# A change to a kernel

A Trainium2 kernel in raw Bass for eight cores. Each change is traced through the code before it is run; then its result is given, and at the end why.

## The inputs

From the reference program:

~~~python
kernel_name = 'mk_recurrent_d1_jaxref_2048_9c1908'
def setup_inputs(seed: int = 0):
    np.random.seed(seed)
    _w = jnp.asarray
    def _L0_attn_setup():
        import jax, jax.numpy as jnp
        import numpy as np
        B, T, FEATS, HEAD = (2, 2048, 2048, 16)
        DIM_HEAD = FEATS // HEAD
        EPS = float(jnp.finfo(jnp.float32).eps)
        def _rms_norm(u, g):
            return u * jax.lax.rsqrt(jnp.mean(u * u, axis=-1, keepdims=True) + EPS) * g
        key = jax.random.key(seed)
        kx, kw = jax.random.split(key)
        x = jax.random.normal(kx, (B, T, FEATS), dtype=jnp.float32)
        W = jax.random.normal(kw, (FEATS, FEATS), dtype=jnp.float32) / np.sqrt(FEATS)
        g1 = jnp.ones((DIM_HEAD,), dtype=jnp.float32)
        g2 = jnp.ones((DIM_HEAD,), dtype=jnp.float32)
        g3 = jnp.ones((DIM_HEAD,), dtype=jnp.float32)
        return {'x': x, 'W': W, 'g1': g1, 'g2': g2, 'g3': g3}
    _L0_attn_in = _L0_attn_setup()
    def _L0_ffn_setup():
        import jax, jax.numpy as jnp
        import numpy as np
        HIDDEN = 2048
        INTER = 8192
        B, S = (4, 1024)
        def _qmatmul(x, w_int8, scale):
            y = jnp.einsum('bsh,ho->bso', x, w_int8.astype(x.dtype))
            return y * scale
        key = jax.random.key(seed)
        ks = jax.random.split(key, 7)
        x = jax.random.normal(ks[0], (B, S, HIDDEN), dtype=jnp.float32)
        w_gate = jax.random.randint(ks[1], (HIDDEN, INTER), -128, 128, dtype=jnp.int32).astype(jnp.int8)
        w_up = jax.random.randint(ks[2], (HIDDEN, INTER), -128, 128, dtype=jnp.int32).astype(jnp.int8)
        w_down = jax.random.randint(ks[3], (INTER, HIDDEN), -128, 128, dtype=jnp.int32).astype(jnp.int8)
        s_gate = jax.random.uniform(ks[4], (INTER,), dtype=jnp.float32) * 0.02 + 0.001
        s_up = jax.random.uniform(ks[5], (INTER,), dtype=jnp.float32) * 0.02 + 0.001
        s_down = jax.random.uniform(ks[6], (HIDDEN,), dtype=jnp.float32) * 0.02 + 0.001
        return {'x': x, 'w_gate': w_gate, 'w_up': w_up, 'w_down': w_down, 's_gate': s_gate, 's_up': s_up, 's_down': s_down}
    _L0_ffn_in = _L0_ffn_setup()
    _d = {
        "L0_attn_x": _L0_attn_in["x"],
        "L0_attn_W": _L0_attn_in["W"],
        "L0_attn_g1": _L0_attn_in["g1"],
        "L0_attn_g2": _L0_attn_in["g2"],
        "L0_attn_g3": _L0_attn_in["g3"],
        "L0_ffn_w_gate": _L0_ffn_in["w_gate"],
        "L0_ffn_w_up": _L0_ffn_in["w_up"],
        "L0_ffn_w_down": _L0_ffn_in["w_down"],
        "L0_ffn_s_gate": _L0_ffn_in["s_gate"],
        "L0_ffn_s_up": _L0_ffn_in["s_up"],
        "L0_ffn_s_down": _L0_ffn_in["s_down"],
    }
    _x0 = _d["L0_attn_x"]
    _d["L0_attn_x"] = jax.random.normal(jax.random.fold_in(jax.random.key(seed), 1), (4, 2048, 2048), dtype=_x0.dtype)
    del _x0
    return _d
~~~

## The kernel

This version passes the check below. Parts that the changes do not touch are left out, as marked.

~~~python
import numpy as np
import ml_dtypes
import concourse.bass as bass
import concourse.mybir as mybir
from concourse.bass_utils import run_bass_kernel_spmd
from contextlib import ExitStack
F32 = mybir.dt.float32
BF16 = mybir.dt.bfloat16
I8 = mybir.dt.int8
AF = mybir.ActivationFunctionType
AX = mybir.AxisListType
ALU = mybir.AluOpType
KB = 1024
NTB = 16
NH = 16
NT = 2048
NC = 2048
ITOT = 8192
SEMAPHORES = (
    "ident_in", "small_in", "consts_set", "gq_set",
    "x_in0", "x_in1", "x_in2", "x_in3", "x_hi0", "x_hi1", "x_hi2", "x_hi3", "xT_in0", "xT_in1",
    "first_in0", "first_in1", "first_in2", "first_gate", "first_up", "first_tanh", "first_gated", "first_fused",
    "ln_part", "ln_mean", "ln_set", "ln_rstd", "xn_half", "xn_set", "xn_turned", "xnT_set", "xnT_copied",
    "w_done", "w_sq", "w_red", "w_rs", "rn_set",
    "shift_max", "shift_set",
    "rnT_in0", "rnT_in1", "rnTq_set", "att_done", "exp_done",
    "cs_done", "cs_kept", "cs_copied", "s_all", "rs_set", "sel_set", "f_high", "f_set", "f_turned", "frow_set", "f_spread", "fbc_set", "z_set", "y_done", "y_set",
    "early_gate", "early_up", "early_tanh", "early_gated", "early_fused",
    "s_done", "s_staged", "s_out0", "s_out1",
    "sd_in", "gu_done", "silu_set", "fuse_set",
    "dn_group", "dn_done", "dn_scaled", "dn_silu", "dn_gated", "dn_out",
)
def build():
    nc = bass.Bass("TRN2", target_bir_lowering=False)
    x_in = nc.dram_tensor("x_in", [NT, NC], F32, kind="ExternalInput")
    wt_in = nc.dram_tensor("wt_in", [NC, NC], F32, kind="ExternalInput")
    ws_in = nc.dram_tensor("ws_in", [NC, NC], F32, kind="ExternalInput")
    g1_in = nc.dram_tensor("g1_in", [128, 1], F32, kind="ExternalInput")
    g2_in = nc.dram_tensor("g2_in", [128, 1], F32, kind="ExternalInput")
    g3_in = nc.dram_tensor("g3_in", [128, 1], F32, kind="ExternalInput")
    wgu_in = nc.dram_tensor("wgu_in", [64, 128, 2, 16, 128], I8, kind="ExternalInput")
    wd_in = nc.dram_tensor("wd_in", [64, 128, 4, 512], I8, kind="ExternalInput")
    sg_in = nc.dram_tensor("sg_in", [128, 64], F32, kind="ExternalInput")
    su_in = nc.dram_tensor("su_in", [128, 64], F32, kind="ExternalInput")
    sd_in = nc.dram_tensor("sd_in", [1, NC], F32, kind="ExternalInput")
    id_in = nc.dram_tensor("id_in", [128, 128], BF16, kind="ExternalInput")
    out_hbm = nc.dram_tensor("out", [1024, NC], F32, kind="ExternalOutput")
    s_dram = nc.dram_tensor("s_dram", [1024, NC], BF16, kind="Internal")
    base = (nc.sbuf_base + 31) & ~31
    def sb(name, shape, dtype, off):
        return nc.alloc_sbuf_tensor_at(name, shape, dtype, offset=base + off)
    xnT_lo = sb("xnT_lo", [128, 16, 1024], BF16, 0)
    rn = sb("rn", [128, 16, 2048], BF16, 32 * KB)
    whT = sb("whT", [128, 16, 2048], BF16, 96 * KB)
    E = sb("E", [128, 24, 1024], BF16, 96 * KB)
    fuse_a = sb("fuse_a", [128, 4, 1024], BF16, 192 * KB)
    fuse_b = sb("fuse_b", [128, 2, 1024], BF16, 202 * KB + 864)
    XS = sb("XS", [128, 2560], BF16, 202 * KB + 864)
    fuse_c = sb("fuse_c", [128, 2, 1024], BF16, 156 * KB)
    fuse_d = sb("fuse_d", [128, 56, 1024], BF16, 32 * KB)
    fuse_e = sb("fuse_e", [128, 1024], BF16, 150 * KB)
    wgu_first = [sb(f"wgu_first{i}", [128, 2, 16, 128], BF16, o * KB)
                 for i, o in enumerate((80, 88, 72))]
    wgu = [sb(f"wgu{i}", [128, 2, 16, 128], BF16, 160 * KB + i * 8 * KB) for i in range(4)]
    wdb = [sb(f"wdb{i}", [128, 4, 512], BF16, 160 * KB + i * 4 * KB) for i in range(8)]
    silu_t = [sb(f"silu_t{i}", [128, 512], F32, 144 * KB + 2 * KB * i) for i in range(2)]
    sd_bc = sb("sd_bc", [128, 2048], F32, 0)
    xr_t = [sb(f"xr_t{i}", [128, 512], F32, 8 * KB + i * 2 * KB) for i in range(4)]
    s_sb = [sb(f"s_sb{i}", [128, 512], BF16, 16 * KB + i * KB) for i in range(4)]
    dsc = [sb(f"dsc{i}", [128, 512], F32, 20 * KB + i * 2 * KB) for i in range(2)]
    dsl = [sb(f"dsl{i}", [128, 512], F32, 24 * KB + i * 2 * KB) for i in range(2)]
    outs_t = [sb(f"outs_t{i}", [128, 512], F32, o * KB) for i, o in enumerate((28, 30, 144, 146))]
    x_t = [sb(f"x_t{i}", [128, 2048], F32, o)
           for i, o in enumerate((160 * KB, 168 * KB, 192 * KB, 32 * KB))]
    xn_t = [sb(f"xn_t{i}", [128, 2048], BF16, 176 * KB + i * 4 * KB) for i in range(2)]
    xnT_t = [sb(f"xnT_t{i}", [128, 16, 128], BF16, 184 * KB + i * 4 * KB) for i in range(2)]
    rnT = [sb(f"rnT{i}", [128, 16, 128], BF16, 160 * KB + i * 4 * KB) for i in range(2)]
    rnTq = [sb(f"rnTq{i}", [128, 16, 128], BF16, 168 * KB + i * 4 * KB) for i in range(2)]
    f_bc = sb("f_bc", [128, 1024], F32, 144 * KB)
    sel = sb("sel", [16, 8, 128], BF16, 148 * KB)
    early_e = sb("early_e", [128, 512], F32, 152 * KB)
    early_g = sb("early_g", [128, 512], F32, 154 * KB)
    ws = [sb(f"ws{i}", [128, 2048], BF16, o * KB) for i, o in enumerate(
        (160, 164, 168, 172, 128, 132, 136, 140, 104))]
    w_sq = [sb(f"w_sq{i}", [128, 512], F32, 203 * KB + i * 2 * KB) for i in range(2)]
    s_stage = [sb(f"s_stage{i}", [128, 2048], BF16, 96 * KB + i * 4 * KB) for i in range(2)]
    sml = 200 * KB
    gv = sb("gv", [128, 4], F32, sml + 64)
    ln_part = [sb(f"ln_part{i}", [128, 4, 6], F32, sml + 640 + 128 * i) for i in range(2)]
    ln_mv = [sb(f"ln_mv{i}", [128, 2], F32, sml + 96 + 32 * i) for i in range(2)]
    ln_sb = [sb(f"ln_sb{i}", [128, 2], F32, sml + 160 + 448 * i) for i in range(2)]
    S1 = [sb(f"S1_{i}", [128, 16], F32, sml + 192 + 64 * i) for i in range(2)]
    S2 = [sb(f"S2_{i}", [128, 16], F32, sml + 320 + 64 * i) for i in range(2)]
    Sc = sb("Sc", [128, 16], F32, sml + 448)
    rS = [sb(f"rS{i}", [128, 16], F32, sml + o) for i, o in enumerate((512, 2432))]
    f_hl = sb("f_hl", [128, 16], BF16, sml + 2304)
    shift = sb("shift", [128, 2], F32, sml + 576)
    ones_c = sb("ones_c", [128, 1], BF16, sml)
    eps = sb("eps", [128, 2], F32, sml + 32)
    rmsS = [sb(f"rmsS{i}", [128, 4], F32, sml + 896 + 32 * i) for i in range(2)]
    rsv = [sb(f"rsv{i}", [128, 8], F32, sml + 960 + 32 * i) for i in range(2)]
    sgv = sb("sgv", [128, 64], F32, sml + 1024)
    suv = sb("suv", [128, 64], F32, sml + 1280)
    ident = sb("ident", [128, 128], BF16, sml + 1536)
    gr1 = sb("gr1", [128, 128], F32, sml + 1792)
    hsg = sb("hsg", [128, 16], F32, sml + 2816)
    hgu = sb("hgu", [128, 16], F32, sml + 2560)
    frow = sb("frow", [16, 128], BF16, sml + 1792)
    gr2 = sb("gr2", [128, 128], F32, sml + 2304)
    with ExitStack() as ctx:
        PS = ctx.enter_context(nc.psum_tensor("PS", [128, 4096], F32))
        sem = {n: ctx.enter_context(nc.semaphore(n)) for n in SEMAPHORES}
        x_ld = [sem["x_in0"], sem["x_in1"], sem["x_in2"], sem["x_in3"]]
        x_hi = [sem["x_hi0"], sem["x_hi1"], sem["x_hi2"], sem["x_hi3"]]
        xT_ld = [sem["xT_in0"], sem["xT_in1"]]
        wt_ld = [ctx.enter_context(nc.semaphore(f"wt_in{i}")) for i in range(8)]
        ws_ld = [ctx.enter_context(nc.semaphore(f"ws_in{i}")) for i in range(16)]
        wgu_ld = [ctx.enter_context(nc.semaphore(f"wgu_in{i}")) for i in range(4)]
        wd_ld = [ctx.enter_context(nc.semaphore(f"wd_in{i}")) for i in range(8)]
        xr_ld = [ctx.enter_context(nc.semaphore(f"xr_in{i}")) for i in range(4)]
        sb_ld = [ctx.enter_context(nc.semaphore(f"sb_in{i}")) for i in range(4)]
        o_st = [ctx.enter_context(nc.semaphore(f"out_st{i}")) for i in range(4)]
        rnT_ld = [sem["rnT_in0"], sem["rnT_in1"]]
        s_st = [sem["s_out0"], sem["s_out1"]]
        block = ctx.enter_context(nc.Block())
        UNITS = ([(tb, q) for q in range(4) for tb in range(4)]
                 + [(tb, q) for tb in range(4, 14) for q in range(4)]
                 + [(14, 0), (14, 1), (15, 0), (15, 1), (14, 2), (14, 3), (15, 2), (15, 3)])
        def unit_bank(i):
            return 512 * ((i + 2) % 6)
        def x_place(tb):
            return tb if tb < 4 else tb % 2
        def x_landed(tb):
            return 16 if tb < 4 else 16 * ((tb - 4) // 2 + 2)
        def last_unit(tb):
            return max(i for i, (tile, q) in enumerate(UNITS) if tile == tb)
        def turn_bank(tb, grp):
            return (2 + 4 * (tb == 1) + grp) % 8
        SLOTS = 24
        def row_block(row):
            return (row + 8) % 16
        def slot_of(s):
            if s < 16:
                return 8 + s // 2, 8 * (s % 2)
            return s - 16, 0
        def column_blocks(s):
            rb, first = slot_of(s)
            if not first:
                return (0, 4)
            return (12, 8) if rb < 12 else (12,)
        def e_slot(h, row):
            return (16 * h + row) % 24
        def first_bank(b, up):
            return 512 * ((6, 0, 4)[b] + up)
        EARLY = 19
        Y_SLOT = (8, 9, 10, 11, 12, 13, 14, 15, 16, 17, 19, 20, 22, 23)
        FILL = (1, 1, 3, 1, 3, 3, 3, 3, 2, 2, 2, 2, 1, 1, 1, 1, 1, 1, 0, 0, 0, 0, 0, 0)
        FILL_0 = (8,) * 2 + (3, 3, 2) * 4 + (2,) * 4 + (1,) * 4 + (2,) * 2
        SUMS = {17: (8, 9, 10, 11), 18: (0, 1), 19: (2,), 20: (3, 4), 21: (5,), 22: (6, 7)}
        def unit_in(h):
            return h + 1
        def U(e):
            return (1, 3, 5)[e] if e < 3 else e + 3
        LATE = EARLY + 3
        def wgu_place(blk):
            return 2 + blk % 2 if blk < 11 else blk % 4
        def wgu_loads(blk):
            return sum(wgu_place(b) == wgu_place(blk) for b in range(blk + 1))
        def fuse_at(blk):
            if blk < 4:
                return fuse_a[:, blk, :]
            if blk < 6:
                return fuse_c[:, blk - 4, :]
            if blk == 10:
                return fuse_e[:, :]
            if blk == 63:
                return fuse_b[:, 0, :]
            return fuse_d[:, {6: 5, 7: 7, 8: 1, 9: 3, 11: 0, 12: 2, 13: 4, 14: 6}.get(blk, blk - 7), :]
        def early_bank(e):
            return 512 * {0: 6, 17: 0}.get(e, 4)
        def late_bank(u):
            return 1024 * ((u - LATE) % 4)
        def down_bank(rt):
            return 512 * ((rt + 4) % 8)
        WS_ORDER = tuple(range(2, 15)) + (1, 15, 0)
        def ws_half(fc, half):
            if fc == 1:
                return fuse_b[:, half, :]
            if 2 <= fc < 7 or fc == 15:
                return rn[:, 2 * min(fc, 7) + half, 1024:2048]
            return ws[fc - 7 if fc else 8][:, 1024 * half:1024 * (half + 1)]
        @block.tensor
        def pe(t):
            t.wait_ge(sem["ident_in"], 16)
            def turn_xn(tb, grp):
# ... lines 196 to 202 left out
                for kk in range(4):
                    k = grp * 4 + kk
                    mm = t.matmul(
                        PS[:, ofs + kk * 128:ofs + (kk + 1) * 128],
                        xn_t[tb % 2][:, 128 * k:128 * (k + 1)], ident[:, :],
                        start=True, stop=True)
                mm.then_inc(sem["xn_turned"], 1)
# ... lines 210 to 276 left out
            def y_matmul(h, m):
                row, n = divmod(m, 2)
                if n == 0:
                    t.wait_ge(sem["z_set"], 16 * h + row + 1)
                if m == 0:
                    t.wait_ge(sem["fbc_set"], h + 1)
                mm = t.matmul(PS[:, 3072 + 512 * n:3584 + 512 * n],
                              rn[:, h, 128 * row_block(row):128 * (row_block(row) + 1)],
                              E[:, e_slot(h, row), 512 * n:512 * (n + 1)],
                              start=(row == 0), stop=(row == 15))
                if m == 31:
                    mm.then_inc(sem["y_done"], 1)
            def early_matmul(e, m):
# ... lines 290 to 304 left out
                elif m == 16:
                    if 2 <= e <= 16:
                        t.wait_ge(sem["frow_set"], e - 1)
                    elif e == 18:
                        t.wait_ge(sem["frow_set"], NH)
                mm = t.matmul(PS[:, pofs:pofs + 512], wgu[wgu_place(blk)][:, up, k, :],
                              xnT_lo[:, k, 512 * half:512 * (half + 1)],
                              start=(k == 0), stop=(k == 15))
# ... lines 313 to 316 left out
            def y_row(h, row):
                for n in range(2):
                    y_matmul(h, 2 * row + n)
            def turn_f(h):
                t.wait_ge(sem["f_set"], h + 1)
                t.wait_ge(sem["early_fused"], h + 2)
                t.matmul(PS[0:16, 2560:2688], f_hl[:, :], ident[:, :],
                         start=True, stop=True).then_inc(sem["f_turned"], 1)
            def spread_f(h):
                t.wait_ge(sem["frow_set"], h + 1)
                if h >= 1:
                    t.wait_ge(sem["y_set"], h)
                else:
                    t.wait_ge(sem["sel_set"], 1)
                for jb in range(8):
                    mm = t.matmul(PS[:, 3072 + 128 * jb:3072 + 128 * (jb + 1)], sel[:, jb, :],
                                  frow[:, :], start=True, stop=True)
                mm.then_inc(sem["f_spread"], 1)
# ... lines 335 to 407 left out
                        if 2 <= fc <= 11:
                            y_row(NH - 1, 4 + fc)
                        t.wait_ge(ws_ld[fc], 32)
                    lhsT = rn[:, fc, 128 * tb:128 * (tb + 1)]
                    for n in range(4):
                        mm = t.matmul(
                            PS[:, pofs + 512 * n:pofs + 512 * (n + 1)],
                            lhsT, ws_half(fc, n // 2)[:, 512 * (n % 2):512 * (n % 2 + 1)],
                            start=(fc == WS_ORDER[0]), stop=(fc == 0))
                    if fc == 0:
                        mm.then_inc(sem["s_done"], 1)
            for u in range(LATE, 128):
                blk, half = divmod(u, 2)
                pg = late_bank(u)
                w = wgu[wgu_place(blk)]
                if half == 0:
                    t.wait_ge(wgu_ld[wgu_place(blk)], 16 * wgu_loads(blk))
                if u == LATE:
                    t.wait_ge(sem["s_staged"], 7)
                elif u == LATE + 2:
                    t.wait_ge(sem["s_staged"], 8)
                elif u >= LATE + 4:
                    t.wait_ge(sem["fuse_set"], u - LATE - 3)
                for k in range(16):
                    t.matmul(PS[:, pg:pg + 512], w[:, 0, k, :],
                             xnT_lo[:, k, 512 * half:512 * (half + 1)],
                             start=(k == 0), stop=(k == 15))
                for k in range(16):
                    mm = t.matmul(PS[:, pg + 512:pg + 1024], w[:, 1, k, :],
                                  xnT_lo[:, k, 512 * half:512 * (half + 1)],
                                  start=(k == 0), stop=(k == 15))
                mm.then_inc(sem["gu_done"], 1)
            for oc in range(4):
                for q in range(12):
                    grp = 16 * oc + q
                    t.wait_ge(wd_ld[grp % 8], 16 * (grp // 8 + 1))
                    for rt in range(8):
                        if grp == 0:
                            t.wait_ge(sem["fuse_set"], 125 - LATE + rt // 2)
                        elif q == 0:
                            t.wait_ge(sem["dn_scaled"], 8 * (oc - 1) + rt + 1)
                        for u in range(4):
                            mm = t.matmul(PS[:, down_bank(rt):down_bank(rt) + 512],
                                          fuse_at(4 * q + u)[:, 128 * rt:128 * (rt + 1)],
                                          wdb[grp % 8][:, u, :],
                                          start=(q == 0 and u == 0), stop=False)
                        if rt == 7:
                            mm.then_inc(sem["dn_group"], 1)
                for rt in range(8):
                    for q in range(12, 16):
                        grp = 16 * oc + q
                        if rt == 0:
                            t.wait_ge(wd_ld[grp % 8], 16 * (grp // 8 + 1))
                            if grp == 15:
                                t.wait_ge(sem["fuse_set"], 128 - LATE)
                        for u in range(4):
                            mm = t.matmul(PS[:, down_bank(rt):down_bank(rt) + 512],
                                          fuse_at(4 * q + u)[:, 128 * rt:128 * (rt + 1)],
                                          wdb[grp % 8][:, u, :],
                                          start=False, stop=(q == 15 and u == 3))
                        if q == 15:
                            mm.then_inc(sem["dn_done"], 1)
                        elif rt == 7:
                            mm.then_inc(sem["dn_group"], 1)
        @block.vector
        def dve(v):
            def gains():
                v.wait_ge(sem["small_in"], 112)
                v.tensor_mul(gv[:, 2:3], gv[:, 0:1], gv[:, 1:2]).then_inc(sem["gq_set"], 1)
                v.wait_ge(sem["gq_set"], 1)
                v.tensor_scalar_mul(gv[:, 2:3], gv[:, 2:3], 0.08838834764831843).then_inc(sem["gq_set"], 1)
                v.tensor_mul(gr1[:, :], gr1[:, :], gr2[:, :]).then_inc(sem["shift_max"], 1)
                v.wait_ge(sem["shift_max"], 1)
                v.tensor_scalar_mul(gr2[:, :], gr1[:, :], -1.0).then_inc(sem["shift_max"], 1)
                v.wait_ge(sem["shift_max"], 2)
                v.tensor_tensor(gr1[:, :], gr1[:, :], gr2[:, :], ALU.max).then_inc(sem["shift_max"], 1)
                v.wait_ge(sem["shift_max"], 3)
                v.reduce_max(shift[:, 0:1], gr1[:, :], axis=AX.X).then_inc(sem["shift_max"], 1)
                v.wait_ge(sem["shift_max"], 4)
                v.tensor_scalar(shift[:, 0:1], shift[:, 0:1], -(128.0 ** 0.5), 64.0,
                                ALU.mult, ALU.add).then_inc(sem["shift_set"], 1)
                v.wait_ge(sem["shift_set"], 1)
                v.tensor_scalar_min(shift[:, 1:2], shift[:, 0:1], 0.0).then_inc(sem["shift_set"], 1)
                v.tensor_scalar_mul(hsg[:, :], sgv[:, 0:16], 0.5).then_inc(sem["gq_set"], 1)
                v.wait_ge(sem["gq_set"], 3)
                v.tensor_mul(hgu[:, :], hsg[:, :], suv[:, 0:16]).then_inc(sem["gq_set"], 1)
            def stats(tb):
                for c in range(4):
                    if c == 0:
                        v.wait_ge(x_ld[x_place(tb)], x_landed(tb))
                    elif tb < 4 and c == 2:
                        v.wait_ge(x_hi[tb], 16)
                    v.bn_stats(ln_part[tb % 2][:, c, :],
                               x_t[x_place(tb)][:, 512 * c:512 * (c + 1)]).then_inc(sem["ln_part"], 1)
                v.wait_ge(sem["ln_part"], 4 * tb + 4)
                if tb >= 2:
                    v.wait_ge(sem["xn_set"], tb - 1)
                v.bn_aggr(ln_mv[tb % 2][:, :], ln_part[tb % 2][:, :, :]).then_inc(sem["ln_mean"], 1)
                v.wait_ge(sem["ln_mean"], tb + 1)
                v.tensor_scalar_mul(ln_mv[tb % 2][:, 0:1], ln_mv[tb % 2][:, 0:1],
                                    -1.0).then_inc(sem["ln_set"], 1)
            def copy_xnT(tb, grp):
                ofs = 512 * turn_bank(tb, grp)
                v.wait_ge(sem["xn_turned"], 4 * tb + grp + 1)
                v.tensor_copy(xnT_lo[:, 4 * grp:4 * (grp + 1), 128 * tb:128 * (tb + 1)],
                              PS[:, ofs:ofs + 512]).then_inc(sem["xnT_set"], 1)
            def first_gate(b):
                ofs = first_bank(b, 0)
                v.wait_ge(sem["first_tanh"], b + 1)
                if b:
                    v.wait_ge(sem["first_fused"], b)
                v.scalar_tensor_tensor(
                    w_sq[1][:, :], w_sq[0][:, :], 1.0, PS[:, ofs:ofs + 512],
                    ALU.add, ALU.mult).then_inc(sem["first_gated"], 1)
            def first_product(b):
                ofs = first_bank(b, 1)
                v.wait_ge(sem["first_gated"], b + 1)
                v.wait_ge(sem["first_up"], b + 1)
                v.scalar_tensor_tensor(
                    fuse_at(b)[:, 0:512], PS[:, ofs:ofs + 512],
                    hgu[:, b:b + 1], w_sq[1][:, :],
                    ALU.mult, ALU.mult).then_inc(sem["first_fused"], 1)
            def sums(i):
                v.wait_ge(sem["w_sq"], i + 1)
                v.reduce_sum(rmsS[i % 2][:, :],
                             bass.AP(w_sq[i % 2], 0, [[512, 128], [128, 4], [1, 128]]),
                             axis=AX.X).then_inc(sem["w_red"], 1)
            def norm(i):
                tb, q = UNITS[i]
                v.wait_ge(sem["w_rs"], 2 * i + 2)
                v.tensor_tensor(
                    bass.AP(rn, 4 * q * 2048 + tb * 128, [[32768, 128], [2048, 4], [1, 128]]),
                    bass.AP(PS, unit_bank(i), [[4096, 128], [128, 4], [1, 128]]),
                    bass.AP(rsv[i % 2], 0, [[8, 128], [1, 4], [0, 128]]),
                    ALU.mult).then_inc(sem["rn_set"], 1)
            for tb in range(2):
# ... lines 544 to 558 left out
            def turned_and_scaled(h):
                v.wait_ge(rnT_ld[h % 2], 16 * (h // 2 + 1))
                v.tensor_scalar_mul(rnTq[h % 2][:, :, :], rnT[h % 2][:, :, :],
                                    gv[:, 2:3]).then_inc(sem["rnTq_set"], 1)
            def row_sums(h):
                v.wait_ge(sem["exp_done"], SLOTS * (h + 1))
# ... lines 565 to 576 left out
            def rows_of_f(h):
                v.wait_ge(sem["f_turned"], h + 1)
                if h >= 1:
                    v.wait_ge(sem["f_spread"], h)
                v.tensor_copy(frow[:, :], PS[0:16, 2560:2688]).then_inc(sem["frow_set"], 1)
            def keep_f(h):
                v.wait_ge(sem["f_spread"], h + 1)
                if h >= 1:
                    v.wait_ge(sem["z_set"], 16 * h)
                v.tensor_copy(f_bc[:, :], PS[:, 3072:4096]).then_inc(sem["fbc_set"], 1)
            def scale_row(h, row):
                if row == 0:
                    v.wait_ge(sem["fbc_set"], h + 1)
                rb = row_block(row)
                v.scalar_tensor_tensor(
                    E[:, e_slot(h, row), :], f_bc[:, :], rS[h % 2][:, rb:rb + 1],
                    E[:, e_slot(h, row), :], ALU.add, ALU.mult).then_inc(sem["z_set"], 1)
            def result(h):
                v.wait_ge(sem["y_done"], h + 1)
                v.tensor_scalar_mul(rn[:, h, 0:1024], PS[:, 3072:4096],
                                    gv[:, 3:4]).then_inc(sem["y_set"], 1)
            def early_gate(e):
                pofs = early_bank(e)
                v.wait_ge(sem["early_tanh"], e + 1)
                if e >= 1:
                    v.wait_ge(sem["early_fused"], e)
                v.scalar_tensor_tensor(
                    early_g[:, :], early_e[:, :], 1.0, PS[:, pofs:pofs + 512],
                    ALU.add, ALU.mult).then_inc(sem["early_gated"], 1)
            def early_product(e):
                blk, half = divmod(U(e), 2)
                pofs = early_bank(e) + 512
                v.wait_ge(sem["early_gated"], e + 1)
                v.wait_ge(sem["early_up"], e + 1)
                v.scalar_tensor_tensor(
                    fuse_at(blk)[:, 512 * half:512 * (half + 1)], PS[:, pofs:pofs + 512],
                    hgu[:, blk:blk + 1], early_g[:, :],
                    ALU.mult, ALU.mult).then_inc(sem["early_fused"], 1)
# ... lines 615 to 622 left out
            norm(63)
            v.tensor_tensor(sel[:, :, :], bass.AP(ident, 0, [[128, 16], [1, 8], [0, 128]]),
                            bass.AP(ident, 8, [[128, 16], [1, 8], [0, 128]]),
                            ALU.add).then_inc(sem["sel_set"], 1)
            for h in range(NH):
# ... lines 628 to 665 left out
                scale_row(NH - 1, row)
            for e in (17, 18):
                early_gate(e)
                early_product(e)
                for row in range(6 * (e - 17) + 2, 6 * (e - 16) + 2):
                    scale_row(NH - 1, row)
            for row in range(14, 16):
                scale_row(NH - 1, row)
            result(NH - 1)
            for tb in range(8):
                v.wait_ge(sem["s_done"], tb + 1)
                if tb >= 2:
                    v.wait_ge(s_st[tb % 2], 16 * (tb // 2))
                v.tensor_copy(s_stage[tb % 2][:, :],
                              PS[:, (tb % 2) * 2048:(tb % 2) * 2048 + 2048]).then_inc(sem["s_staged"], 1)
            for u in range(LATE, 128):
                blk, half = divmod(u, 2)
                pu = late_bank(u) + 512
                v.wait_ge(sem["gu_done"], u - LATE + 1)
                v.wait_ge(sem["silu_set"], u - LATE + 1)
                if u == 78:
                    v.wait_ge(s_st[0], 64)
                    v.wait_ge(s_st[1], 64)
                v.scalar_tensor_tensor(
                    fuse_at(blk)[:, 512 * half:512 * (half + 1)], PS[:, pu:pu + 512],
                    suv[:, blk:blk + 1], silu_t[u % 2][:, :],
                    ALU.mult, ALU.mult).then_inc(sem["fuse_set"], 1)
            v.wait_ge(sem["sd_in"], 16)
            def span(i):
                return (0, 512) if i < 31 else (256 * (i - 31), 256 * (i - 30))
            def scale_bank(i):
                oc, rt = divmod(min(i, 31), 8)
                a, b = span(i)
                v.wait_ge(sem["dn_done"], min(i, 31) + 1)
                if i >= 2:
                    v.wait_ge(sem["dn_out"], i - 1)
                v.tensor_tensor(dsc[i % 2][:, a:b], PS[:, down_bank(rt) + a:down_bank(rt) + b],
                                sd_bc[:, 512 * oc + a:512 * oc + b],
                                ALU.mult).then_inc(sem["dn_scaled"], 1)
            def gate_and_add(i):
                t4 = min(i, 31) % 4
                a, b = span(i)
                v.wait_ge(sem["dn_silu"], i + 1)
                v.wait_ge(sb_ld[t4], 16 * (min(i, 31) // 4 + 1))
                v.tensor_tensor(dsc[i % 2][:, a:b], dsl[i % 2][:, a:b], s_sb[t4][:, a:b],
                                ALU.mult).then_inc(sem["dn_gated"], 1)
                v.wait_ge(xr_ld[t4], 16 * (min(i, 31) // 4 + 1))
                if i >= 4:
                    v.wait_ge(o_st[t4], 16 * (min(i, 31) // 4))
                v.wait_ge(sem["dn_gated"], i + 1)
                v.tensor_tensor(outs_t[t4][:, a:b], dsc[i % 2][:, a:b], xr_t[t4][:, a:b],
                                ALU.add).then_inc(sem["dn_out"], 1)
            scale_bank(0)
            for i in range(33):
                if i == 31:
                    scale_bank(32)
                elif i < 30 and i % 8 != 7:
                    scale_bank(i + 1)
                gate_and_add(i)
                if i == 30 or i < 30 and i % 8 == 7:
                    scale_bank(i + 1)
        @block.scalar
        def act(s):
            s.dma_start(out=ident[:, :], in_=id_in.ap()).then_inc(sem["ident_in"], 16)
            for tb in range(4):
                s.dma_start(out=x_t[tb][:, 1024:2048],
                            in_=x_in[128 * tb:128 * (tb + 1), 1024:2048]).then_inc(x_hi[tb], 16)
            s.dma_start(out=gv[:, 0:1], in_=g1_in.ap()).then_inc(sem["small_in"], 16)
            s.dma_start(out=gv[:, 1:2], in_=g2_in.ap()).then_inc(sem["small_in"], 16)
            s.dma_start(out=gv[:, 3:4], in_=g3_in.ap()).then_inc(sem["small_in"], 16)
            s.dma_start(out=gr1[:, :], in_=bass.AP(g1_in, 0, [[0, 128], [1, 128]])).then_inc(sem["small_in"], 16)
            s.dma_start(out=gr2[:, :], in_=bass.AP(g2_in, 0, [[0, 128], [1, 128]])).then_inc(sem["small_in"], 16)
            s.dma_start(out=sgv[:, :], in_=sg_in.ap()).then_inc(sem["small_in"], 16)
            s.dma_start(out=suv[:, :], in_=su_in.ap()).then_inc(sem["small_in"], 16)
            s.wait_ge(sem["consts_set"], 3)
            s.activation(rsv[0][:, 4:5], eps[:, 0:1], AF.Ln, bias=0.0, scale=1.0)
            def normalize(tb):
                mv, sc = ln_mv[tb % 2], ln_sb[tb % 2]
                s.wait_ge(sem["ln_set"], tb + 1)
                s.activation(sc[:, 0:1], mv[:, 1:2], AF.Ln, bias=eps[:, 0:1],
                             scale=1.0).then_inc(sem["ln_rstd"], 1)
                s.wait_ge(sem["ln_rstd"], 3 * tb + 1)
                s.activation(sc[:, 0:1], sc[:, 0:1], AF.Exp, bias=0.0,
                             scale=-0.5).then_inc(sem["ln_rstd"], 1)
                s.wait_ge(sem["ln_rstd"], 3 * tb + 2)
                s.activation(sc[:, 1:2], mv[:, 0:1], AF.Identity, bias=0.0,
                             scale=sc[:, 0:1]).then_inc(sem["ln_rstd"], 1)
                s.wait_ge(sem["ln_rstd"], 3 * tb + 3)
                if 2 <= tb < 6:
                    s.wait_ge(sem["xn_turned"], 4 * (tb - 1))
                elif tb >= 6:
                    s.wait_ge(xT_ld[tb % 2], 16 * ((tb - 6) // 2 + 1))
                if tb in (1, 3):
                    s.activation(xn_t[tb % 2][:, 0:1024], x_t[tb][:, 0:1024], AF.Identity,
                                 bias=sc[:, 1:2], scale=sc[:, 0:1]).then_inc(sem["xn_half"], 1)
                    s.activation(xn_t[tb % 2][:, 1024:2048], x_t[tb][:, 1024:2048], AF.Identity,
                                 bias=sc[:, 1:2], scale=sc[:, 0:1]).then_inc(sem["xn_set"], 1)
                else:
                    s.activation(xn_t[tb % 2][:, :], x_t[x_place(tb)][:, :], AF.Identity,
                                 bias=sc[:, 1:2], scale=sc[:, 0:1]).then_inc(sem["xn_set"], 1)
            def root(i):
                s.wait_ge(sem["w_red"], i + 1)
                if i >= 2:
                    s.wait_ge(sem["rn_set"], i - 1)
                s.activation(rsv[i % 2][:, 0:4], rmsS[i % 2][:, :], AF.Ln, bias=eps[:, 1:2],
                             scale=1.0).then_inc(sem["w_rs"], 1)
                s.wait_ge(sem["w_rs"], 2 * i + 1)
                s.activation(rsv[i % 2][:, 0:4], rsv[i % 2][:, 0:4], AF.Exp, bias=0.0,
                             scale=-0.5).then_inc(sem["w_rs"], 1)
            def copy_xnT(tb, grp):
                ofs = 512 * turn_bank(tb, grp)
                s.wait_ge(sem["xn_turned"], 4 * tb + grp + 1)
                s.copy(xnT_lo[:, 4 * grp:4 * (grp + 1), 128 * tb:128 * (tb + 1)],
                       PS[:, ofs:ofs + 512]).then_inc(sem["xnT_copied"], 1)
            for tb in range(2):
                normalize(tb)
            for grp in range(2, 4):
                copy_xnT(1, grp)
            for tb in range(2, 4):
                normalize(tb)
            for grp in range(2):
                copy_xnT(3, grp)
            s.wait_ge(sem["gq_set"], 4)
            for b in range(3):
                ofs = first_bank(b, 0)
                s.wait_ge(sem["first_gate"], b + 1)
                if b:
                    s.wait_ge(sem["first_gated"], b)
                s.activation(w_sq[0][:, :], PS[:, ofs:ofs + 512], AF.Tanh, bias=0.0,
                             scale=hsg[:, b:b + 1]).then_inc(sem["first_tanh"], 1)
            for i in range(64):
                pofs = unit_bank(i)
                s.wait_ge(sem["w_done"], i + 1)
                if i >= 2:
                    s.wait_ge(sem["w_red"], i - 1)
                else:
                    s.wait_ge(sem["first_fused"], 3)
                s.activation(w_sq[i % 2][:, :], PS[:, pofs:pofs + 512], AF.Square,
                             bias=0.0, scale=128.0 ** -0.5).then_inc(sem["w_sq"], 1)
                if i >= 1:
                    root(i - 1)
# ... lines 807 to 809 left out
            def early_tanh(e):
                blk, pofs = U(e) // 2, early_bank(e)
                s.wait_ge(sem["early_gate"], e + 1)
                if e >= 1:
                    s.wait_ge(sem["early_gated"], e)
                s.activation(early_e[:, :], PS[:, pofs:pofs + 512], AF.Tanh, bias=0.0,
                             scale=hsg[:, blk:blk + 1]).then_inc(sem["early_tanh"], 1)
# ... lines 817 to 842 left out
            for u in range(LATE, 128):
# ... lines 844 to 848 left out
                s.activation(silu_t[u % 2][:, :], PS[:, pg:pg + 512], AF.Silu,
                             bias=0.0, scale=sgv[:, blk:blk + 1]).then_inc(sem["silu_set"], 1)
            for i in range(33):
                a, b = (0, 512) if i < 31 else (256 * (i - 31), 256 * (i - 30))
# ... lines 853 to 858 left out
        def sp_queue(y):
            def load_x(tb):
                y.dma_start(out=x_t[x_place(tb)][:, :],
                            in_=x_in[128 * tb:128 * (tb + 1), :]).then_inc(x_ld[x_place(tb)], 16)
# ... lines 863 to 880 left out
            def turn(h):
                y.dma_start_transpose(
                    out=rnT[h % 2][:, :, :], in_=rn[:, h, :]).then_inc(rnT_ld[h % 2], 16)
# ... lines 884 to 895 left out
            y.dma_start(out=sd_bc[:, :],
                        in_=bass.AP(sd_in, 0, [[0, 128], [1, 2048]])).then_inc(sem["sd_in"], 16)
            def load_x_and_s(i):
                oc, rt = divmod(i, 8)
                y.dma_start(out=xr_t[i % 4][:, :],
                            in_=x_in[128 * rt:128 * (rt + 1),
                                     512 * oc:512 * (oc + 1)]).then_inc(xr_ld[i % 4], 16)
                y.dma_start(out=s_sb[i % 4][:, :],
                            in_=s_dram[128 * rt:128 * (rt + 1),
                                       512 * oc:512 * (oc + 1)]).then_inc(sb_ld[i % 4], 16)
# ... lines 906 to 918 left out
        def pool(g):
# ... lines 920 to 923 left out
            g.dma_start(out=wgu_first[0][:, :, :, :],
                        in_=wgu_in[0, :, :, :, :]).then_inc(sem["first_in0"], 16)
            g.wait_ge(x_hi[1], 16)
            g.dma_start(out=wgu_first[1][:, :, :, :],
                        in_=wgu_in[1, :, :, :, :]).then_inc(sem["first_in1"], 16)
            g.dma_start(out=wgu_first[2][:, :, :, :],
                        in_=wgu_in[2, :, :, :, :]).then_inc(sem["first_in2"], 16)
            g.wait_ge(x_hi[2], 16)
            for i in range(8):
# ... lines 933 to 935 left out
                g.dma_start(out=whT[:, 8 * kh:8 * kh + 8, 512 * q:512 * (q + 1)],
                            in_=wt_in[1024 * kh:1024 * (kh + 1),
                                      512 * q:512 * (q + 1)].rearrange(
                                "(k p) c -> p k c", k=8)).then_inc(wt_ld[i], 16)
            def load_wgu(blk):
                if blk >= 2:
                    g.wait_ge(wgu_ld[wgu_place(blk)], 16 * (wgu_loads(blk) - 1))
                g.dma_start(out=wgu[wgu_place(blk)][:, :, :, :],
                            in_=wgu_in[blk, :, :, :, :]).then_inc(wgu_ld[wgu_place(blk)], 16)
            def load_ws(fc):
                for half in range(2):
                    g.dma_start(out=ws_half(fc, half),
                                in_=ws_in[128 * fc:128 * (fc + 1),
                                          1024 * half:1024 * (half + 1)]).then_inc(ws_ld[fc], 16)
            g.wait_ge(xT_ld[1], 96)
# ... lines 951 to 955 left out
            for i in range(7):
                g.wait_ge(sem["early_up"], 2 * i + 1 if i else 2)
                load_wgu(i + 3)
                g.wait_ge(sem["y_set"], 2 * i + 2)
                if i >= 2:
                    load_ws(i)
            g.wait_ge(sem["early_up"], 15)
            load_wgu(10)
            g.wait_ge(sem["att_done"], SLOTS * (NH - 1))
            load_ws(7)
            load_ws(9)
            g.wait_ge(sem["early_up"], 17)
            load_wgu(11)
            g.wait_ge(sem["att_done"], SLOTS * NH)
            load_ws(8)
            load_ws(10)
            g.wait_ge(sem["cs_done"], NH)
            load_ws(1)
            g.wait_ge(sem["y_done"], NH - 1)
            for fc in range(11, 15):
                load_ws(fc)
            g.wait_ge(sem["y_done"], NH)
            load_ws(15)
            load_ws(0)
            g.wait_ge(sem["s_done"], 8)
            for blk in range(12, 64):
                if blk >= 15:
                    g.wait_ge(sem["gu_done"], 2 * (blk - 14))
                load_wgu(blk)
            for grp in range(64):
                if grp < 8:
                    g.wait_ge(sem["gu_done"], 2 * (50 + grp // 2))
                else:
                    seen = grp - 7
                    g.wait_ge(sem["dn_group"], seen - seen // 16)
                    if seen % 16 == 0:
                        g.wait_ge(sem["dn_done"], seen // 2)
                    g.wait_ge(wd_ld[grp % 8], 16 * (grp // 8))
                g.dma_start(out=wdb[grp % 8][:, :, :],
                            in_=wd_in[grp, :, :, :]).then_inc(wd_ld[grp % 8], 16)
    return nc
_NC_CACHE = {}
def _get_nc():
    if "nc" not in _NC_CACHE:
        _NC_CACHE["nc"] = build()
    return _NC_CACHE["nc"]
def kernel(L0_attn_x, L0_attn_W, L0_attn_g1, L0_attn_g2, L0_attn_g3,
           L0_ffn_w_gate, L0_ffn_w_up, L0_ffn_w_down,
           L0_ffn_s_gate, L0_ffn_s_up, L0_ffn_s_down):
    x = np.ascontiguousarray(np.asarray(L0_attn_x, dtype=np.float32))
    W = np.ascontiguousarray(np.asarray(L0_attn_W, dtype=np.float32))
    g1 = np.asarray(L0_attn_g1, np.float32).reshape(128, 1)
    g2 = np.asarray(L0_attn_g2, np.float32).reshape(128, 1)
    g3 = np.asarray(L0_attn_g3, np.float32).reshape(128, 1)
    wg = np.asarray(L0_ffn_w_gate, np.int8)
    wu = np.asarray(L0_ffn_w_up, np.int8)
    wd = np.asarray(L0_ffn_w_down, np.int8)
    sg = np.asarray(L0_ffn_s_gate, np.float32)
    su = np.asarray(L0_ffn_s_up, np.float32)
    sd = np.asarray(L0_ffn_s_down, np.float32).reshape(1, 2048)
    wt = np.ascontiguousarray(W.T)
    wgu = np.ascontiguousarray(
        np.stack([wg, wu]).reshape(2, 16, 128, 64, 128).transpose(3, 2, 0, 1, 4))
    wd4 = np.ascontiguousarray(
        wd.reshape(16, 4, 128, 4, 512).transpose(3, 0, 2, 1, 4).reshape(64, 128, 4, 512))
    sgv = np.ascontiguousarray(sg.reshape(64, 128).T)
    suv = np.ascontiguousarray(su.reshape(64, 128).T)
    ident = np.eye(128).astype(ml_dtypes.bfloat16)
    common = {
        "wt_in": wt, "ws_in": W, "g1_in": g1, "g2_in": g2, "g3_in": g3,
        "wgu_in": wgu, "wd_in": wd4, "sg_in": sgv, "su_in": suv,
        "sd_in": sd, "id_in": ident,
    }
    in_maps = []
    for c in range(8):
        b, g = c // 2, c % 2
        if g == 0:
            xc = x[b]
        else:
            xc = np.ascontiguousarray(np.concatenate([x[b][1024:], x[b][:1024]], axis=0))
        in_maps.append(dict(common, x_in=xc))
    nc = _get_nc()
    res = run_bass_kernel_spmd(nc, in_maps, core_ids=list(range(8)))
    out = np.empty((4, 2048, 2048), np.float32)
    for c in range(8):
        b, g = c // 2, c % 2
        out[b, 1024 * g:1024 * (g + 1), :] = res.results[c]["out"]
    return out
~~~

## The check

Each version is built for the chip and then run in the instruction-level simulator with its race detector on. The run must end, and the outputs must be finite and agree with the reference within bounds. A version can fail by a data race, a semaphore race, a deadlock, NaN or inf, wrong values, a read of memory that it has not written, or a refusal by the build. The simulator fills memory that was never written with NaN and refuses most reads of bytes that still belong to an earlier tile.

## Change 1, to the kernel above

~~~diff
--- before.py
+++ after.py
@@ -35,13 +35,10 @@
     x_in = nc.dram_tensor("x_in", [NT, NC], F32, kind="ExternalInput")
     wt_in = nc.dram_tensor("wt_in", [NC, NC], F32, kind="ExternalInput")
     ws_in = nc.dram_tensor("ws_in", [NC, NC], F32, kind="ExternalInput")
-    g1_in = nc.dram_tensor("g1_in", [128, 1], F32, kind="ExternalInput")
-    g2_in = nc.dram_tensor("g2_in", [128, 1], F32, kind="ExternalInput")
-    g3_in = nc.dram_tensor("g3_in", [128, 1], F32, kind="ExternalInput")
+    gs_in = nc.dram_tensor("gs_in", [128, 132], F32, kind="ExternalInput")
+    gr_in = nc.dram_tensor("gr_in", [1, 256], F32, kind="ExternalInput")
     wgu_in = nc.dram_tensor("wgu_in", [64, 128, 2, 16, 128], I8, kind="ExternalInput")
     wd_in = nc.dram_tensor("wd_in", [64, 128, 4, 512], I8, kind="ExternalInput")
-    sg_in = nc.dram_tensor("sg_in", [128, 64], F32, kind="ExternalInput")
-    su_in = nc.dram_tensor("su_in", [128, 64], F32, kind="ExternalInput")
     sd_in = nc.dram_tensor("sd_in", [1, NC], F32, kind="ExternalInput")
     id_in = nc.dram_tensor("id_in", [128, 128], BF16, kind="ExternalInput")
     out_hbm = nc.dram_tensor("out", [1024, NC], F32, kind="ExternalOutput")
@@ -85,7 +82,8 @@
     w_sq = [sb(f"w_sq{i}", [128, 512], F32, 203 * KB + i * 2 * KB) for i in range(2)]
     s_stage = [sb(f"s_stage{i}", [128, 2048], BF16, 96 * KB + i * 4 * KB) for i in range(2)]
     sml = 200 * KB
-    gv = sb("gv", [128, 4], F32, sml + 64)
+    gs = sb("gs", [128, 132], F32, sml + 1024)
+    sgv, suv, gv = gs[:, 0:64], gs[:, 64:128], gs[:, 128:132]
     ln_part = [sb(f"ln_part{i}", [128, 4, 6], F32, sml + 640 + 128 * i) for i in range(2)]
     ln_mv = [sb(f"ln_mv{i}", [128, 2], F32, sml + 96 + 32 * i) for i in range(2)]
     ln_sb = [sb(f"ln_sb{i}", [128, 2], F32, sml + 160 + 448 * i) for i in range(2)]
@@ -99,14 +97,12 @@
     eps = sb("eps", [128, 2], F32, sml + 32)
     rmsS = [sb(f"rmsS{i}", [128, 4], F32, sml + 896 + 32 * i) for i in range(2)]
     rsv = [sb(f"rsv{i}", [128, 8], F32, sml + 960 + 32 * i) for i in range(2)]
-    sgv = sb("sgv", [128, 64], F32, sml + 1024)
-    suv = sb("suv", [128, 64], F32, sml + 1280)
-    ident = sb("ident", [128, 128], BF16, sml + 1536)
-    gr1 = sb("gr1", [128, 128], F32, sml + 1792)
+    ident = sb("ident", [128, 128], BF16, sml + 2048)
+    gr = sb("gr", [128, 256], F32, 203 * KB)
+    gr1, gr2 = gr[:, 0:128], gr[:, 128:256]
     hsg = sb("hsg", [128, 16], F32, sml + 2816)
     hgu = sb("hgu", [128, 16], F32, sml + 2560)
     frow = sb("frow", [16, 128], BF16, sml + 1792)
-    gr2 = sb("gr2", [128, 128], F32, sml + 2304)
     with ExitStack() as ctx:
         PS = ctx.enter_context(nc.psum_tensor("PS", [128, 4096], F32))
         sem = {n: ctx.enter_context(nc.semaphore(n)) for n in SEMAPHORES}
@@ -472,7 +468,7 @@
         @block.vector
         def dve(v):
             def gains():
-                v.wait_ge(sem["small_in"], 112)
+                v.wait_ge(sem["small_in"], 32)
                 v.tensor_mul(gv[:, 2:3], gv[:, 0:1], gv[:, 1:2]).then_inc(sem["gq_set"], 1)
                 v.wait_ge(sem["gq_set"], 1)
                 v.tensor_scalar_mul(gv[:, 2:3], gv[:, 2:3], 0.08838834764831843).then_inc(sem["gq_set"], 1)
@@ -730,13 +726,8 @@
             for tb in range(4):
                 s.dma_start(out=x_t[tb][:, 1024:2048],
                             in_=x_in[128 * tb:128 * (tb + 1), 1024:2048]).then_inc(x_hi[tb], 16)
-            s.dma_start(out=gv[:, 0:1], in_=g1_in.ap()).then_inc(sem["small_in"], 16)
-            s.dma_start(out=gv[:, 1:2], in_=g2_in.ap()).then_inc(sem["small_in"], 16)
-            s.dma_start(out=gv[:, 3:4], in_=g3_in.ap()).then_inc(sem["small_in"], 16)
-            s.dma_start(out=gr1[:, :], in_=bass.AP(g1_in, 0, [[0, 128], [1, 128]])).then_inc(sem["small_in"], 16)
-            s.dma_start(out=gr2[:, :], in_=bass.AP(g2_in, 0, [[0, 128], [1, 128]])).then_inc(sem["small_in"], 16)
-            s.dma_start(out=sgv[:, :], in_=sg_in.ap()).then_inc(sem["small_in"], 16)
-            s.dma_start(out=suv[:, :], in_=su_in.ap()).then_inc(sem["small_in"], 16)
+            s.dma_start(out=gs[:, :], in_=gs_in.ap()).then_inc(sem["small_in"], 16)
+            s.dma_start(out=gr[:, :], in_=bass.AP(gr_in, 0, [[0, 128], [1, 256]])).then_inc(sem["small_in"], 16)
             s.wait_ge(sem["consts_set"], 3)
             s.activation(rsv[0][:, 4:5], eps[:, 0:1], AF.Ln, bias=0.0, scale=1.0)
             def normalize(tb):
@@ -1020,10 +1011,12 @@
         wd.reshape(16, 4, 128, 4, 512).transpose(3, 0, 2, 1, 4).reshape(64, 128, 4, 512))
     sgv = np.ascontiguousarray(sg.reshape(64, 128).T)
     suv = np.ascontiguousarray(su.reshape(64, 128).T)
+    gs = np.ascontiguousarray(np.concatenate([sgv, suv, g1, g2, g3, g3], axis=1))
+    gr = np.ascontiguousarray(np.concatenate([g1, g2]).reshape(1, 256))
     ident = np.eye(128).astype(ml_dtypes.bfloat16)
     common = {
-        "wt_in": wt, "ws_in": W, "g1_in": g1, "g2_in": g2, "g3_in": g3,
-        "wgu_in": wgu, "wd_in": wd4, "sg_in": sgv, "su_in": suv,
+        "wt_in": wt, "ws_in": W, "gs_in": gs, "gr_in": gr,
+        "wgu_in": wgu, "wd_in": wd4,
         "sd_in": sd, "id_in": ident,
     }
     in_maps = []
~~~

### Trace

1. The hunks in order.
- Hunk 1: DRAM inputs `g1_in`, `g2_in`, `g3_in`, `sg_in`, `su_in` go; `gs_in` [128, 132] and `gr_in` [1, 256], both F32, come.
- Hunk 2: `gv` at `sml + 64` goes; `gs` [128, 132] F32 sits at `sml + 1024`; `sgv`, `suv`, `gv` become its slices 0:64, 64:128, 128:132.
- Hunk 3: `ident` moves from `sml + 1536` to `sml + 2048`; `gr` [128, 256] F32 sits at `203 * KB`; `gr1`, `gr2` are its halves.
- Hunk 4: the wait in `gains` on `small_in` goes from 112 to 32.
- Hunk 5: seven DMAs on the ScalarE queue become two, each adding 16 to `small_in`.
- Hunk 6: the host builds `gs` and `gr`.

2. Do the host arrays match? `[sgv, suv, g1, g2, g3, g3]` along axis 1 gives 64 + 64 + 4 = 132 columns, so `gv` holds g1, g2, g3, g3. `gv[:, 2:3]` is overwritten by `tensor_mul(gv[:, 2:3], gv[:, 0:1], gv[:, 1:2])` after the `small_in` wait, and `result` reads `gv[:, 3:4]` = g3. Concatenating two [128, 1] arrays gives [256, 1], reshaped to g1 then g2; the pattern `[[0, 128], [1, 256]]` repeats that row on 128 partitions. The Trainium skill, page "DMA: Bandwidth & Descriptors", allows a source to repeat. Values are as before.

3. Can the wait for 32 be met early? Two DMAs give 16 each, total 32. The same page says that only the full count means all data landed; 32 is the full count of both. No other printed line increments `small_in`.

4. Byte ranges at `sml` = 200 KiB. `gs` takes 132 × 4 = 528 bytes, 1024 to 1552. `rsv[1]` starts at 992 and ends at 1024. `ident` takes 256 bytes, 2048 to 2304. `frow` takes 256 bytes, 1792 to 2048. `f_hl` starts at 2304. So `ident` fits between `frow` and `f_hl` exactly. Bytes 2048 to 2304 were formerly the upper half of `gr1` (1792 to 2304), which has left. The slices start at byte 1024, 1280, 1536, all multiples of 4. A slice of a slice, such as `gv[:, 2:3]`, is column 130 of `gs`. The hand-built `bass.AP(ident, ...)` still names a tensor, not a slice. These ranges overlap nothing.

5. The range of `gr`: 203 KiB = 207872, length 1024, to 208896. `w_sq[0]` is [128, 512] F32 at `203 * KB`, 207872 to 209920, so `gr` lies on the first half of `w_sq[0]`. `fuse_b` and `XS` start at 202 × 1024 + 864 = 207712 and cover it too. `hsg` ends at `sml + 2880` = 207680, below both. The highest address does not grow.

6. Who touches those bytes, in which order? The DMA writes `gr`. `gains` then accesses it:
- `tensor_mul(gr1, gr1, gr2)`, `shift_max` 1;
- `tensor_scalar_mul(gr2, gr1, -1.0)`, `shift_max` 2;
- `tensor_tensor(gr1, gr1, gr2, ALU.max)`, `shift_max` 3;
- `reduce_max(shift[:, 0:1], gr1)`, `shift_max` 4, the last read.

Each waits on the one before. `gr1` and `gr2` are disjoint column ranges, start on partition 0, and the copy-like second op has no overlap of input and output.

The first printed write to `w_sq[0]` is ScalarE's `activation(w_sq[0][:, :], PS[...], AF.Tanh, ...)` for b = 0. Is it ordered after `reduce_max`? It stands behind `s.wait_ge(sem["gq_set"], 4)`. The increments of `gq_set` are: 1 `tensor_mul` on `gv`, 2 the scale, 3 `hsg`, 4 `hgu`. Between `reduce_max` and the third increment VectorE executes `v.wait_ge(sem["shift_max"], 4)`, which is met only when `reduce_max` has completed, since the increment is attached to that instruction. The `hsg` and `hgu` instructions follow that wait in VectorE's stream. So `gq_set` reaching 4 implies the last read of `gr` is complete, and the DMA write before it through `small_in` 32. The Tanh write is ordered by a chain of waits, without leaning on queue order.

7. Later users of the same bytes. For b = 1, 2 the Tanh follows the same `gq_set` wait. `first_gate(0)` reads `w_sq[0]` after `first_tanh` 1, when all 512 columns have been rewritten under the name `w_sq0`. The Square for i = 0 waits `first_fused` 3; for i = 62 it waits `w_red` 61; both lie behind the `gq_set` wait on ScalarE. `fuse_b` is written by `load_ws(1)` after `cs_done` reaches `NH`, and by `fuse_at(63)` at u = 126, 127, far downstream. No line reads `gr` after `shift_max` 4.

8. `XS` has no access in the printed lines; its writers and readers are left out, as are the first pool lines and the call of `gains`. It shares bytes with `w_sq[0]` and `w_sq[1]`, so this place stays open: the printed lines show no `XS` access before `gq_set` 4.

9. Readers of the moved constants. `ident` is still loaded by the first ScalarE DMA with `ident_in`; TensorE waits `ident_in` 16. VectorE's `sel` line reads it after `norm(63)`, behind `w_rs`, `w_red`, `w_sq` and `w_done` from TensorE. Nothing printed writes 2048 to 2304 any more. `sgv` is read by ScalarE's Silu behind `gq_set` 4; `suv` and `gv` by VectorE, ordered by the `small_in` wait in `gains`. One new point: `gs` is one tensor, and VectorE writes column 130 while ScalarE later reads columns 11 to 63. The bytes differ, and the write completes at `gq_set` 2, before the wait for 4.

10. What goes with the removed DMAs? They carried no waits, only 112 of increments, replaced by 32 on both sides. The old overlaps of `gr1` with `frow` and of `gr2` with `f_hl`, `rS[1]` and `hgu` disappear. Both new DMAs are F32 to F32 with no cast, legal from ScalarE, with contiguous rows of 528 and 1024 bytes. Their neighbours are the `x_hi` loads into `x_t[0..3]`; `x_t[2]` at 192 KiB ends at 200 KiB exactly, below `gs`.

11. Weighing. Counts, shapes and byte ranges close. The riskiest new access is ScalarE's Tanh write into `w_sq[0]` over `gr`; it is closed by `s.wait_ge(sem["gq_set"], 4)` together with `v.wait_ge(sem["shift_max"], 4)`. The remaining exposure is the unprinted use of `XS` over the same bytes, which would show as a data race if it fell before `gains` ends. On the printed lines the version should pass.

Verdict before the run: it passes the check (chance of passing: 85 in 100).

### Result

The version passed the check. It also gave the right result on a Trainium2 chip.

## Why change 1 passed

A near version read memory that it had not written, or went out of bounds:

~~~text
RuntimeError: Attempt to read data for sbuf tensor gv_117 (id: 80) accessed memory that's potentially conflicting with
  - gs_116 (line 48, 
~~~

From that version to this one:

~~~diff
--- before.py
+++ after.py
@@ -84,5 +84,5 @@
     sml = 200 * KB
     gs = sb("gs", [128, 132], F32, sml + 1024)
-    gv = sb("gv", [128, 4], F32, sml + 1536)
+    sgv, suv, gv = gs[:, 0:64], gs[:, 64:128], gs[:, 128:132]
     ln_part = [sb(f"ln_part{i}", [128, 4, 6], F32, sml + 640 + 128 * i) for i in range(2)]
     ln_mv = [sb(f"ln_mv{i}", [128, 2], F32, sml + 96 + 32 * i) for i in range(2)]
@@ -98,13 +98,10 @@
     rmsS = [sb(f"rmsS{i}", [128, 4], F32, sml + 896 + 32 * i) for i in range(2)]
     rsv = [sb(f"rsv{i}", [128, 8], F32, sml + 960 + 32 * i) for i in range(2)]
-    sgv = sb("sgv", [128, 64], F32, sml + 1024)
-    suv = sb("suv", [128, 64], F32, sml + 1280)
     ident = sb("ident", [128, 128], BF16, sml + 2048)
     gr = sb("gr", [128, 256], F32, 203 * KB)
-    gr1 = sb("gr1", [128, 128], F32, 203 * KB)
+    gr1, gr2 = gr[:, 0:128], gr[:, 128:256]
     hsg = sb("hsg", [128, 16], F32, sml + 2816)
     hgu = sb("hgu", [128, 16], F32, sml + 2560)
     frow = sb("frow", [16, 128], BF16, sml + 1792)
-    gr2 = sb("gr2", [128, 128], F32, 203 * KB + 512)
     with ExitStack() as ctx:
         PS = ctx.enter_context(nc.psum_tensor("PS", [128, 4096], F32))
~~~

The easiest place to break was the naming of the merged constants. The DMA writes under one name, `s.dma_start(out=gs[:, :], in_=gs_in.ap())`, and the first read after the `small_in` wait is `tensor_mul(gv[:, 2:3], gv[:, 0:1], gv[:, 1:2])`. The line `sgv, suv, gv = gs[:, 0:64], gs[:, 64:128], gs[:, 128:132]` keeps that read inside the tensor that was written.

The near version instead had `gv = sb("gv", [128, 4], F32, sml + 1536)`: the same bytes (1024 + 128 × 4 = 1536, up to 1552), but a separate tensor that no instruction had written. The message names the pair: a read of `gv_117` conflicting with `gs_116`. The rule comes from the message and the check: the simulator refuses most reads of bytes that still belong to another tensor, even when a wait orders them. `sgv`, `suv`, `gr1` and `gr2` had the same defect and were likely next; the run stopped at `gv`.

In the original kernel `gv` was also its own tensor, protected by DMAs that wrote `gv[:, 0:1]` and `gv[:, 1:2]` under that name. By address the near version would likely read the right bytes on a chip (not run). The overlay of `gr` on `w_sq[0]` holds through `gq_set` 4.

The trace in hindsight. Step 4 decided the naming risk with "`gv[:, 2:3]`, is column 130 of `gs`", though it never stated that a separate tensor over those bytes would be refused; the trace ranked the `w_sq[0]` overlay first, and step 6 closed that with `shift_max` 4 and `gq_set` 4. Steps 6 to 9 rested on the left-out call of `gains`; step 7's "No line reads `gr`" covers printed lines only; step 9 rested on left-out TensorE lines. The pass settles step 8's open doubt: no race on `XS` over `gr` was reported.

To carry over. When several small loads are merged into one DMA, check that every old name becomes a slice of the tensor the DMA writes, not a second tensor allocated over the same bytes. Then check the last read of any relocated buffer against the first write of the tensor it now overlays.
